# A change to a kernel

A Trainium2 kernel in Tile for eight cores. Each change is traced through the code before it is run; then its result is given, and at the end why.

## The inputs

From the reference program:

~~~python
kernel_name = 'mk_vit_tower_d1_tok_img256_r4_616a53'
~~~

The reference program's inputs, by name, type and shape, before any split over the cores:

~~~text
x: bfloat16 [32, 64, 64, 1]
L0_tok_p_w: bfloat16 [32, 3]
L0_tok_p_b: bfloat16 [32]
L0_tok_fw: bfloat16 [4, 2, 32, 32, 12, 12, 2]
L0_tok_w1_w: bfloat16 [4, 32, 32]
L0_tok_w1_b: bfloat16 [4, 32]
L0_tok_w2_w: bfloat16 [4, 32, 32]
L0_tok_w2_b: bfloat16 [4, 32]
L0_tok_q1_w: bfloat16 [4, 32]
L0_tok_q1_b: bfloat16 [4]
L0_tok_q2_w: bfloat16 [1, 4]
L0_tok_q2_b: bfloat16 [1]
L0_attn_Wq: bfloat16 [64, 512]
L0_attn_bq: bfloat16 [512]
L0_attn_Wk: bfloat16 [64, 512]
L0_attn_bk: bfloat16 [512]
L0_attn_Wv: bfloat16 [64, 512]
L0_attn_bv: bfloat16 [512]
L0_attn_Wu: bfloat16 [512, 64]
L0_attn_bu: bfloat16 [64]
L0_ffn_Wq_pk: bfloat16 [64, 512]
L0_ffn_pk_keys: bfloat16 [2, 64, 8, 32]
L0_ffn_Wq: bfloat16 [64, 512]
L0_ffn_keys_table: bfloat16 [32768, 64]
L0_ffn_values_table: bfloat16 [32768, 64]
L0_ffn_Wo: bfloat16 [512, 64]
~~~

## The kernel

This version passes the check below.

~~~python
import ml_dtypes
import numpy as np
import concourse.bass as bass
from concourse import mybir
F = mybir.ActivationFunctionType
OP = mybir.AluOpType
AX = mybir.AxisListType
BF = mybir.dt.bfloat16
HF = mybir.dt.float16
FP = mybir.dt.float32
def input_shard_spec():
    return {"x": (("core_a", "core_b", "hbm"), None, None, None)}
def V(t, p0, pn, off, dims):
    b = t[p0:p0 + pn]
    return bass.AP(b.tensor, b.offset + off, [list(b.ap[0])] + [list(d) for d in dims])
def _dft():
    n = np.arange(64)
    th = 2 * np.pi / 64
    kx = np.r_[0:12, 52:64]
    ky = np.arange(12)
    cyy, syy = np.cos(th * np.outer(n, ky)) / 8, np.sin(th * np.outer(n, ky)) / 8
    cxx, sxx = np.cos(th * np.outer(n, kx)) / 8, np.sin(th * np.outer(n, kx)) / 8
    wy = np.where(ky == 0, 1.0, 2.0)
    FY = np.zeros((2, 64, 2, 12, 2))
    for o in range(2):
        FY[o, :, o, :, 0] = cyy
        FY[o, :, o, :, 1] = -syy
    FY = FY.reshape(128, 48)
    IX = np.zeros((12, 2, 2, 2, 2, 2, 64))
    for h in range(2):
        for b in range(2):
            C, S = cxx[:, h * 12:h * 12 + 12].T, sxx[:, h * 12:h * 12 + 12].T
            IX[:, h, b, 0, 0, b] = C
            IX[:, h, b, 1, 0, b] = -S
            IX[:, h, b, 0, 1, b] = S
            IX[:, h, b, 1, 1, b] = C
    IX = np.concatenate([IX.reshape(96, 256), np.zeros((1, 256))])
    IX[96, :128] = 0.125
    IY = np.zeros((2, 16, 4, 2, 4, 32))
    FN = np.zeros((4, 32, 2, 4, 12, 2))
    for o in range(4):
        for u in range(2):
            IY[0, :12, o, u, o] = (cyy.T * wy[:, None])[:, 32 * u:32 * u + 32]
            IY[1, :12, o, u, o] = (-syy.T * wy[:, None])[:, 32 * u:32 * u + 32]
            FN[o, :, u, o, :, 0] = cyy[32 * u:32 * u + 32]
            FN[o, :, u, o, :, 1] = -syy[32 * u:32 * u + 32]
    IY = IY.reshape(128, 256)
    FN = FN.reshape(128, 192)
    FX = np.zeros((2, 64, 2, 2, 12, 2, 2))
    for h in range(2):
        for b in range(2):
            C, S = cxx[:, h * 12:h * 12 + 12], sxx[:, h * 12:h * 12 + 12]
            FX[b, :, 0, h, :, b, 0] = C
            FX[b, :, 0, h, :, b, 1] = -S
            FX[b, :, 1, h, :, b, 0] = S
            FX[b, :, 1, h, :, b, 1] = C
    FX = FX.reshape(128, 192)
    lin = np.linspace(0.0, 1.0, 64).astype(np.float32).astype(np.float64)
    gx = np.broadcast_to(lin[:, None], (64, 64))
    gy = gx.T
    CG = np.zeros((4, 32, 2, 3, 12, 2, 2))
    for s, g in ((1, gx), (2, gy), (3, np.ones((64, 64)))):
        z = np.fft.fft2(g, norm="ortho")
        for h in range(2):
            for a in range(3):
                for j in range(4):
                    zz = z[kx[h * 12:h * 12 + 12], 4 * a + j]
                    CG[j, s, h, a, :, :, 0] = zz.real[:, None]
                    CG[j, s, h, a, :, :, 1] = zz.imag[:, None]
    CG = CG.reshape(128, 288)
    I128 = np.eye(128)
    D32 = np.tile(np.eye(32), (4, 1))
    SO = np.zeros((32, 4, 4, 32))
    for o in range(4):
        SO[:, o, o] = 1.0
    SO = SO.reshape(128, 128)
    LG = np.repeat(np.eye(32), 4, axis=0)
    return dict(FY=FY, IX=IX, IY=IY, FX=FX, CG=CG, I128=I128, D32=D32, FN=FN, SO=SO, LG=LG)
def _pack16():
    d = _dft()
    cols, off, o = [], {}, 0
    for k in ("I128", "FY", "FX", "CG", "IX", "IY", "FN", "D32", "SO", "LG"):
        m = np.zeros((128, d[k].shape[1]), np.float16)
        m[:d[k].shape[0]] = d[k].astype(np.float16)
        off[k] = o
        o += m.shape[1]
        cols.append(m)
    return np.ascontiguousarray(np.concatenate(cols, 1)), off
def _pack32():
    lin = np.linspace(0.0, 1.0, 64).astype(np.float32)
    i = np.tile(np.arange(64), 2)
    m = np.zeros((128, 128 + 64 + 3), np.float32)
    m[:, :128] = np.eye(128)
    m[:, 128:192] = lin[None]
    m[:, 192] = lin[i]
    m[:, 193] = (i > 0)
    m[:, 194] = -1.0 * (np.arange(128) % 64 >= 48)
    return m
def _packb():
    i = np.tile(np.arange(64), 2)[:, None]
    j = np.arange(64)[None]
    m = np.zeros((128, 256), np.float32)
    m[:, :64] = np.where(j >= i, -1e30, 0.0)
    m[:, 64:128] = np.where(j <= i, 0.0, -1e30)
    m[:, 128:] = np.eye(128)
    return m
def _packsel():
    m = np.zeros((2, 2, 8, 8, 2, 64), np.float32)
    for b in range(2):
        for p in range(8):
            m[:, b, p, p, b] = 1.0
    return m.reshape(32, 1024).astype(ml_dtypes.bfloat16)
def kernel(tc, ins, outs):
    _body(tc, ins, outs, None)
def _body(tc, ins, outs, dbg):
    from contextlib import ExitStack
    nc = tc.nc
    out = outs[0]
    PSUM = bass.MemoryType.PSUM
    p16, O16 = _pack16()
    c16_d = nc.inline_tensor(p16, name="c16")
    c32_d = nc.inline_tensor(_pack32(), name="c32")
    cb_d = nc.inline_tensor(_packb(), name="cbf")
    sel_d = nc.inline_tensor(_packsel(), name="sel")
    mm = nc.tensor.matmul
    def tap(name, ap):
        if dbg is not None and name in dbg:
            nc.gpsimd.dma_start(out=dbg[name], in_=ap)
    EG = mybir.EngineType
    def after(eng):
        for i in reversed(nc.cur_bb.bb.instructions):
            if i.engine == eng and "DMA" not in type(i).__name__:
                return tc.issue_after(i)
        raise RuntimeError("no instruction")
    flip = [0]
    def evac(out_, in_, eng=None):
        if eng is None:
            flip[0] ^= 1
            eng = "a" if flip[0] else "v"
        if eng == "a":
            nc.scalar.copy(out_, in_)
        elif eng == "v":
            nc.vector.tensor_copy(out_, in_)
        else:
            nc.gpsimd.tensor_copy(out_, in_)
    es = ExitStack()
    with es:
        cst = es.enter_context(tc.tile_pool(name="cst", bufs=1))
        tokes = es.enter_context(ExitStack())
        fwp = tokes.enter_context(tc.tile_pool(name="fwp", bufs=2))
        tk = tokes.enter_context(tc.tile_pool(name="tk", bufs=1))
        xs = cst.tile([128, 2, 64], BF, name="xs")
        c16 = cst.tile([128, p16.shape[1]], HF, name="c16t")
        c32 = cst.tile([128, 195], FP, name="c32t")
        cb = cst.tile([128, 256], BF, name="cbt")
        pcat = tk.tile([32, 32], BF, name="pcat")
        w1n = tk.tile([128, 32], BF, name="w1n")
        w2n = tk.tile([128, 32], BF, name="w2n")
        w2k = tk.tile([32, 4, 32], BF, name="w2k")
        q1T = tk.tile([32, 4], BF, name="q1T")
        b1r = tk.tile([128, 4, 32], BF, name="b1r")
        b2r = tk.tile([64, 4], BF, name="b2r")
        b2s = tk.tile([64, 4], FP, name="b2s")
        bsum = tk.tile([32, 5], BF, name="bsum")
        qbc = cst.tile([128, 9], BF, name="qbc")
        fws = []
        def load_fw(l, mid=None):
            t = fwp.tile([128, 9216], BF, name="fw", tag="fw")
            for h in range(2):
                src = ins["L0_tok_fw"][l, h].rearrange("i o x y c -> i (o x y c)")
                nc.sync.dma_start(out=t[64 * h:64 * h + 32, :], in_=src)
                if mid and h == 0:
                    mid()
                nc.sync.dma_start(out=t[64 * h + 32:64 * h + 64, 0:9215], in_=src[:, 1:9216])
            fws.append(t)
        nc.vector.memset(pcat[:], 0.0)
        nc.sync.dma_start(out=xs[:], in_=ins["x"][:, :, :, :].rearrange("(bp b2) x y c -> (b2 x) bp (y c)", bp=2))
        with nc.allow_non_contiguous_dma(reason="tiny"):
            nc.scalar.dma_start(out=pcat[:, 0:3], in_=ins["L0_tok_p_w"][:, :])
            nc.scalar.dma_start(out=pcat[:, 3:4], in_=ins["L0_tok_p_b"][:].rearrange("(p o) -> p o", o=1))
        def early():
            nc.sync.dma_start(out=c16[:], in_=c16_d[:, :])
            nc.sync.dma_start(out=w1n[:], in_=ins["L0_tok_w1_w"].rearrange("l o i -> (l o) i"))
            nc.sync.dma_start(out=w2n[:], in_=ins["L0_tok_w2_w"].rearrange("l o i -> (l o) i"))
        load_fw(0, early)
        nc.scalar.preload_act_table(F.Exp)
        with nc.allow_non_contiguous_dma(reason="tiny"):
            nc.gpsimd.dma_start(out=b1r[96:97, :, :], in_=ins["L0_tok_w1_b"].rearrange("(u l) o -> u l o", u=1))
            for g in range(2):
                nc.gpsimd.dma_start(out=b2r[32 * g:32 * g + 32, :], in_=ins["L0_tok_w2_b"].rearrange("l o -> o l"))
            nc.gpsimd.dma_start(out=w2k[:], in_=ins["L0_tok_w2_w"].rearrange("l o i -> o l i"))
            nc.gpsimd.dma_start(out=q1T[:], in_=ins["L0_tok_q1_w"].rearrange("m i -> i m"))
        nc.gpsimd.dma_start(out=c32[:], in_=c32_d[:, :])
        nc.gpsimd.dma_start(out=cb[:], in_=cb_d[:, :])
        with nc.allow_non_contiguous_dma(reason="tiny"):
            nc.gpsimd.dma_start(out=bsum[:, 0:4], in_=ins["L0_tok_w2_b"].rearrange("l o -> o l"))
            nc.gpsimd.dma_start(out=bsum[:, 4:5], in_=ins["L0_tok_p_b"][:].rearrange("(p o) -> p o", o=1))
            nc.gpsimd.dma_start(out=qbc[:, 0:4], in_=ins["L0_tok_q1_b"][:].partition_broadcast(128))
            nc.gpsimd.dma_start(out=qbc[:, 4:8], in_=ins["L0_tok_q2_w"].rearrange("u m -> (u m)").partition_broadcast(128))
            nc.gpsimd.dma_start(out=qbc[:, 8:9], in_=ins["L0_tok_q2_b"][:].partition_broadcast(128))
        load_fw(1)
        o_ = lambda k, w, p0=0, pn=128, e=0: c16[p0:p0 + pn, O16[k] + e:O16[k] + e + w]
        I16 = o_("I128", 128)
        I32 = c32[:, 0:128]
        Ib = cb[:, 128:256]
        wqkv = cst.tile([65, 3, 512], BF, name="wqkv")
        wu = cst.tile([128, 4, 64], BF, name="wu")
        bu = cst.tile([1, 64], BF, name="bu")
        wpk = cst.tile([64, 8, 2, 32], BF, name="wpk")
        wfq = cst.tile([64, 512], BF, name="wfq")
        wo = cst.tile([128, 4, 64], BF, name="wo")
        kn = cst.tile([64, 2, 256], BF, name="kn")
        def load_weights():
            for i, n in enumerate("qkv"):
                nc.sync.dma_start(out=wqkv[0:64, i, :], in_=ins["L0_attn_W" + n][:, :])
                nc.sync.dma_start(out=wqkv[64:65, i, :], in_=ins["L0_attn_b" + n][:].rearrange("(u e) -> u e", u=1))
            nc.sync.dma_start(out=wu[:], in_=ins["L0_attn_Wu"].rearrange("(k p) e -> p k e", p=128))
            nc.sync.dma_start(out=bu[:], in_=ins["L0_attn_bu"][:].rearrange("(u e) -> u e", u=1))
            for p in range(2):
                nc.sync.dma_start(out=wpk[:, :, p, :], in_=ins["L0_ffn_Wq_pk"][:, p * 256:p * 256 + 256].rearrange("e (h d) -> e h d", h=8))
            nc.sync.dma_start(out=wfq[:], in_=ins["L0_ffn_Wq"][:, :])
            nc.sync.dma_start(out=wo[:], in_=ins["L0_ffn_Wo"].rearrange("(k p) e -> p k e", p=128))
            nc.sync.dma_start(out=kn[:], in_=ins["L0_ffn_pk_keys"].rearrange("p k h d -> k p (h d)"))
        ones = cst.tile([1, 128], BF, name="ones")
        nc.gpsimd.memset(ones[:], 1.0)
        zt = cst.tile([128, 256], HF, name="zt")
        nc.gpsimd.memset(zt[:], 0.0)
        mhalf = cst.tile([128, 2], FP, name="mhalf")
        nc.gpsimd.memset(mhalf[:], -0.5)
        tabA = cst.tile([128, 6, 2, 32, 64], BF, name="tabA")
        K0s = cst.tile([128, 2, 64], BF, name="K0s")
        K0P = cst.tile([128, 2, 2, 128], BF, name="K0P")
        K1X = cst.tile([128, 2, 16, 64], BF, name="K1X")
        KB = cst.tile([64, 8, 2, 64], BF, name="KB")
        KP = cst.tile([128, 8, 8, 128], BF, name="KP")
        KS = cst.tile([128, 8, 2, 128], BF, name="KS")
        Q = [cst.tile([128, 256], HF, name="Q%d" % h) for h in range(8)]
        def load_tab(t, h, hs):
            for i, n in enumerate(("keys", "values")):
                for b in range(2):
                    src = ins["L0_ffn_%s_table" % n][h * 4096:(h + 1) * 4096, :].rearrange(
                        "(i b k) d -> b i (k d)", b=2, k=32)[b]
                    nc.sync.dma_start(out=V(t, 64 * b, 64, (hs * 2 + i) * 2048, [[1, 2048]]), in_=src)
        def prep_keys():
            nc.gpsimd.memset(KB[:], 0.0)
            nc.gpsimd.memset(K0P[:], 0.0)
            nc.gpsimd.memset(KS[32:64], 0.0)
            nc.gpsimd.tensor_copy(V(KS, 32, 32, 0, [[64, 32], [1, 32]]), V(c16, 32, 32, O16["D32"], [[0, 32], [1, 32]]))
            nc.gpsimd.memset(KS[64:66], 0.0)
            nc.gpsimd.memset(V(KS, 64, 2, 32, [[64, 32], [1, 32]]), 1.0)
            for p in range(2):
                for hg in range(2):
                    ps = bank()
                    mm(ps[:, 0:64], lhsT=kn[:, p, hg * 128:hg * 128 + 128], rhs=I16[0:64, 0:64], start=True, stop=True)
                    if p == 0:
                        evac(K0s[:, hg], ps[:, 0:64], "v")
                        for c in range(2):
                            for hl in range(2):
                                nc.gpsimd.tensor_copy(V(K0P, 0, 128, hg * 256 + c * 128 + 32 + hl * 16, [[64, 2], [8, 2], [1, 8]]),
                                                      V(K0s, 0, 128, hg * 64 + c * 8, [[16, 2], [32, 2], [1, 8]]))
                    else:
                        evac(K1X[:, hg, 0], ps[:, 0:64], "v")
                        nc.gpsimd.tensor_copy(K1X[:, hg, 1:16], V(K1X, 0, 128, hg * 1024, [[0, 15], [1, 64]]))
            for hh in range(4):
                hs = slice(32 * hh, 32 * hh + 32)
                for g in range(2):
                    nc.sync.dma_start(out=V(KP, 64 * g, 32, hh * 1024, [[4096, 2], [1, 1024]]), in_=K1X[hs].rearrange("d g r i -> d g (r i)"))
                nc.sync.dma_start(out=V(KB, 0, 32, hh * 128, [[512, 2], [1, 64]]), in_=K0s[hs])
                nc.sync.dma_start(out=V(KB, 32, 32, hh * 128 + 64, [[512, 2], [1, 64]]), in_=K1X[hs, :, 0, :])
                nc.sync.dma_start(out=V(KS, 0, 32, hh * 256, [[1024, 2], [1, 256]]), in_=K0P[hs].rearrange("d g c m -> d g (c m)"))
        H = tk.tile([128, 3, 12, 4, 2, 4, 2], HF, name="H")
        X1 = tk.tile([128, 2, 8, 16, 4], HF, name="X1")
        Y = tk.tile([128, 2, 2, 12, 32], HF, name="Y")
        nc.vector.memset(Y[:], 0.0)
        W1B = tk.tile([128, 4, 4, 32], BF, name="W1B")
        WE = tk.tile([128, 4, 32], BF, name="WE")
        WEN = tk.tile([128, 4, 32], BF, name="WEN")
        w2p = tk.tile([128, 4, 32], BF, name="w2p")
        w1p = tk.tile([128, 4, 32], BF, name="w1p")
        coef = tk.tile([128, 4, 8, 4], FP, name="coef")
        BASE = tk.tile([128, 2, 4, 64], FP, name="BASE")
        BS = tk.tile([128, 2, 2, 4, 64], HF, name="BS")
        pq = tokes.enter_context(tc.tile_pool(name="pq", bufs=1, space=PSUM))
        pp = tokes.enter_context(tc.tile_pool(name="pp", bufs=7, space=PSUM))
        bank = lambda: pp.tile([128, 512], FP, name="pb", tag="pb")
        ps = bank()
        xh = tk.tile([128, 128], HF, name="xh")
        nc.vector.tensor_copy(xh[:], xs[:].rearrange("p a b -> p (a b)"))
        mm(ps[:, 0:128], lhsT=xh[:], rhs=I16, start=True, stop=True)
        xT = tk.tile([128, 128], HF, name="xT")
        evac(xT[:], ps[:, 0:128], "a")
        ps = bank()
        mm(ps[:, 0:48], lhsT=xT[:], rhs=o_("FY", 48), start=True, stop=True)
        evac(Y[:, :, :, :, 0], ps[:, 0:48].rearrange("p (b k c) -> p b c k", b=2, k=12), "a")
        nc.vector.memset(H[:], 0.0)
        nc.vector.memset(W1B[:], 0.0)
        nc.vector.memset(X1[:], 0.0)
        ps = bank()
        pc4 = tk.tile([32, 4, 32], BF, name="pc4")
        nc.vector.tensor_copy(pc4[:], V(pcat, 0, 32, 0, [[0, 4], [1, 32]]))
        mm(ps[:, 0:32], lhsT=pc4[:].rearrange("p j i -> p (j i)"), rhs=I16[0:32, 0:32], start=True, stop=True)
        evac(WE[:, 3, :], ps[:, 0:32], "v")
        nc.vector.tensor_copy(w2p[:], V(w2n, 0, 128, 0, [[0, 4], [1, 32]]))
        nc.vector.tensor_copy(w1p[:], V(w1n, 0, 128, 0, [[0, 4], [1, 32]]))
        ps = bank()
        mm(ps[:, 0:128], lhsT=w2p[:].rearrange("p j i -> p (j i)"), rhs=I16, start=True, stop=True)
        evac(WE[:, 0:3, :], ps[:, 0:96].rearrange("p (l i) -> p l i", l=3), "v")
        nc.vector.tensor_scalar(WEN[:], WE[:], -1.0, None, op0=OP.mult)
        ps = bank()
        mm(ps[:, 0:128], lhsT=w1p[:].rearrange("p j i -> p (j i)"), rhs=I16, start=True, stop=True)
        for j in range(4):
            evac(W1B[32 * j:32 * j + 32, :, j, :], ps[32 * j:32 * j + 32, 0:128].rearrange("p (l o) -> p l o", l=4), "v")
        def stepD(first):
            Z = tk.tile([128, 2, 3, 12, 4, 2], HF, name="Z", tag="Z", bufs=2)
            for bp in range(2):
                ps = bank()
                for a in range(3):
                    for ci in range(2):
                        mm(V(ps, 0, 128, a * 48, [[144, 2], [1, 48]]),
                           lhsT=V(Y, 0, 128, bp * 768 + ci * 384 + a * 128, [[1, 128]]),
                           rhs=o_("FX", 96, e=96 * ci), start=(ci == 0), stop=(ci == 1))
                zo = V(Z, 0, 128, bp * 4, [[8, 72], [1, 4]])
                if first:
                    nc.vector.tensor_tensor(zo, ps[:, 0:288].rearrange("p (n k) -> p n k", k=4),
                                            o_("CG", 288).rearrange("p (n k) -> p n k", k=4), op=OP.add)
                else:
                    evac(zo, ps[:, 0:288].rearrange("p (n k) -> p n k", k=4))
            return Z
        def stepE(Z, idx, first):
            for j in range(4):
                ps = bank()
                if not first:
                    for h in range(1, 2):
                        mm(ps[64 * h:64 * h + 64, 0:288], lhsT=I16[64 * h:64 * h + 64, 64 * h:64 * h + 64],
                           rhs=V(H, 64 * h, 64, h * 8 + j * 16, [[64, 36], [1, 8]]),
                           start=True, stop=False, tile_position=(64 * h, 64 * h))
                pj = slice(32 * j, 32 * j + 32)
                for h in range(2):
                    g0, g1 = 64 * h, 64 * h + 32
                    st = first or h == 0
                    mm(ps[g0:g0 + 32, 0:288], lhsT=WE[pj, idx, :], rhs=V(Z, 32 * j, 32, h * 288, [[1, 288]]),
                       start=st, stop=True, tile_position=(32 * j, g0))
                    mm(V(ps, g1, 32, 0, [[2, 144]]), lhsT=WEN[pj, idx, :], rhs=V(Z, 32 * j, 32, h * 288 + 1, [[2, 144]]),
                       start=st, stop=st, tile_position=(32 * j, g1))
                    mm(V(ps, g1, 32, 1, [[2, 144]]), lhsT=WE[pj, idx, :], rhs=V(Z, 32 * j, 32, h * 288, [[2, 144]]),
                       start=st, stop=True, tile_position=(32 * j, g1))
                for h in range(2):
                    Hv = V(H, 64 * h, 64, h * 8 + j * 16, [[64, 36], [1, 8]])
                    pv = ps[64 * h:64 * h + 64, 0:288].rearrange("p (n k) -> p n k", k=8)
                    if h == 0 and not first:
                        nc.vector.tensor_tensor(Hv, pv, Hv, op=OP.add)
                    else:
                        evac(Hv, pv, "va"[h])
        Z = stepD(True)
        stepE(Z, 3, True)
        tap("H0", H[:])
        def qcoef():
            ps = bank()
            mm(ps[:, 0:4], lhsT=w2k[:].rearrange("o l i -> o (l i)"), rhs=q1T[:], start=True, stop=True)
            cc_ = tk.tile([128, 4], FP, name="cc_")
            evac(cc_[:], ps[:, 0:4], "v")
            ce = tk.tile([128, 32, 4], HF, name="ce")
            nc.vector.tensor_tensor(ce[:], V(c16, 0, 128, O16["LG"], [[1, 32], [0, 4]]), V(cc_, 0, 128, 0, [[0, 32], [1, 4]]), op=OP.mult)
            ps = bank()
            mm(ps[:, 0:128], lhsT=o_("SO", 128), rhs=ce[:].rearrange("p a m -> p (a m)"), start=True, stop=True)
            evac(coef[:], ps[:, 0:128].rearrange("p (l s m) -> p l s m", l=4, s=8), "v")
        qf = cst.tile([128, 9], FP, name="qf")
        def base():
            bs1 = tk.tile([32, 1], FP, name="bs1")
            nc.vector.tensor_reduce(bs1[:], bsum[:], axis=AX.X, op=OP.add)
            bs2 = tk.tile([32, 2], BF, name="bs2")
            nc.vector.tensor_copy(bs2[:, 0:1], bs1[:])
            nc.vector.tensor_tensor(bs2[:, 1:2], bs1[:], bs2[:, 0:1], op=OP.subtract)
            ps = bank()
            for k in range(3):
                mm(ps[:, 4 * k:4 * k + 4], lhsT=V(pcat, 0, 32, k, [[0, 128]]), rhs=q1T[:], start=True, stop=True)
            mm(ps[:, 12:16], lhsT=V(bs2, 0, 32, 0, [[0, 128]]), rhs=q1T[:], start=True, stop=False)
            mm(ps[:, 12:16], lhsT=V(bs2, 0, 32, 1, [[0, 128]]), rhs=q1T[:], start=False, stop=True)
            cA = tk.tile([128, 16], FP, name="cA")
            evac(cA[:], ps[:, 0:16], "v")
            nc.vector.tensor_copy(qf[:], qbc[:])
            nc.vector.tensor_tensor(cA[:, 12:16], cA[:, 12:16], qf[:, 0:4], op=OP.add)
            cx = tk.tile([128, 4], FP, name="cx")
            nc.vector.scalar_tensor_tensor(cx[:], cA[:, 4:8], c32[:, 192:193], cA[:, 12:16], op0=OP.mult, op1=OP.add)
            for m in range(4):
                t = tk.tile([128, 64], FP, name="bt", tag="bt", bufs=2)
                nc.vector.tensor_scalar(t[:], c32[:, 128:192], cA[:, 8 + m:9 + m], cx[:, m:m + 1], op0=OP.mult, op1=OP.add)
                for bp in range(2):
                    nc.vector.scalar_tensor_tensor(BASE[:, bp, m, :], xs[:, bp, :], cA[:, m:m + 1], t[:], op0=OP.mult, op1=OP.add)
            nc.gpsimd.tensor_copy(BS[:, 0], BASE[:])
            nc.gpsimd.tensor_tensor(BS[:, 1], BASE[:], BS[:, 0], op=OP.subtract)
        with after(EG.DVE):
            qcoef()
        qacc = pq.tile([128, 2, 256], FP, name="qacc")
        with after(EG.PE):
            mm(qacc[:].rearrange("p a b -> p (a b)"), lhsT=I16, rhs=V(zt, 0, 128, 0, [[0, 2], [1, 256]]), start=True, stop=False)
        qrs, rrs = [], []
        def qmm(l):
            for og in range(8):
                for bp in range(2):
                    for half in range(2):
                        mm(qacc[:, bp, half * 128:half * 128 + 128], lhsT=rrs[l][:, bp, half, og, :],
                           rhs=qrs[l][:, og].rearrange("p m y -> p (m y)"), start=False, stop=False)
        nc.gpsimd.tensor_scalar(b2s[:], b2r[:], 64.0, None, op0=OP.mult)
        for l in range(4):
            nc.gpsimd.tensor_scalar(V(X1, 96, 1, 0, [[512, 2], [64, 8], [1, 4]]), V(b1r, 96, 1, l * 32, [[0, 2], [4, 8], [1, 4]]),
                                    64.0, None, op0=OP.mult)
            QR = tk.tile([128, 8, 4, 32], HF, name="QR", tag="QR", bufs=2)
            nc.gpsimd.tensor_tensor(QR[:].rearrange("p a m y -> p (a m) y"),
                                    V(c16, 0, 128, O16["D32"], [[0, 32], [1, 32]]),
                                    V(coef, 0, 128, l * 32, [[1, 32], [0, 32]]), op=OP.mult)
            qrs.append(QR)
            W = fws[l]
            G = tk.tile([128, 2, 36, 2, 4], HF, name="G", tag="G", bufs=2)
            for k, (q0, qn) in enumerate(((0, 32), (32, 4))):
                ps = bank()
                for q in range(q0, q0 + qn):
                    a, x = divmod(q, 12)
                    for j in range(4):
                        mm(ps[32 * j:32 * j + 32, (q - q0) * 16:(q - q0) * 16 + 16],
                           lhsT=V(W, 0, 128, x * 24 + a * 8 + j * 2, [[288, 32]]),
                           rhs=V(H, 0, 128, q * 64 + j * 16, [[1, 16]]), start=True, stop=True, tile_position=(0, 32 * j))
                for bp in range(2):
                    evac(G[:, bp, q0:q0 + qn].rearrange("p q h k -> p (q h) k"), V(ps, 0, 128, bp * 4, [[8, 2 * qn], [1, 4]]), "av"[bp])
            if l == 0:
                load_weights()
            if l + 2 < 4:
                load_fw(l + 2)
            if l == 1:
                for g in range(2):
                    nc.sync.dma_start(out=KP[64 * g + 32:64 * g + 64, :, :, :].rearrange("r h p i -> r h (p i)"),
                                      in_=bass.AP(sel_d, 0, [[1024, 32], [0, 8], [1, 1024]]))
            if l >= 2:
                for h in range(3):
                    load_tab(tabA, (l - 2) * 3 + h, (l - 2) * 3 + h)
            if l == 2:
                with after(EG.DVE):
                    prep_keys()
            if l < 3:
                for g in range(2):
                    hd = V(H, 32 * g, 32, g, [[2, 4]])
                    nc.gpsimd.tensor_scalar(hd, hd, b2s[32 * g:32 * g + 32, l:l + 1], None, op0=OP.add)
            for bp in range(2):
                ps = bank()
                for a in range(3):
                    mm(ps[0:96, 128 * a:128 * a + 128], lhsT=V(G, 0, 128, bp * 288 + a * 96, [[1, 96]]),
                       rhs=W1B[:, l].rearrange("p j o -> p (j o)"), start=True, stop=True)
                evac(X1[0:96, bp, :, 0:12, :], ps[0:96, 0:384].rearrange("p (k g o) -> p g k o", k=12, g=8), "av"[bp])
            T = tk.tile([128, 2, 8, 128], HF, name="T", tag="T", bufs=1)
            for bp in range(2):
                for oq in range(2):
                    ps = bank()
                    for o in range(4):
                        og = oq * 4 + o
                        for c in range(2):
                            mm(ps[64 * c:64 * c + 64, o * 128:o * 128 + 128],
                               lhsT=X1[:, bp, og].rearrange("p k o -> p (k o)"),
                               rhs=o_("IX", 128, e=128 * c), start=True, stop=True, tile_position=(0, 64 * c))
                    evac(T[:, bp, oq * 4:oq * 4 + 4, :], ps[:].rearrange("p (o x) -> p o x", o=4), "av"[oq])
            Rr = tk.tile([128, 2, 2, 8, 128], HF, name="R", tag="R", bufs=2)
            rrs.append(Rr)
            for bp in range(2):
                for oq in range(2):
                    for half in range(2):
                        ps = bank()
                        mm(ps[:], lhsT=o_("IY", 128, e=128 * half), rhs=T[:, bp, oq * 4:oq * 4 + 4, :].rearrange("p o x -> p (o x)"),
                           start=True, stop=True)
                        ro = Rr[:, bp, half, oq * 4:oq * 4 + 4, :].rearrange("p o x -> p (o x)")
                        if half == 0:
                            nc.scalar.activation(ro, ps[:], F.Relu)
                        else:
                            nc.vector.tensor_scalar(ro, ps[:], 0.0, None, op0=OP.max)
            if l == 0:
                tap("R0", Rr[:])
            if l < 3:
                for bp in range(2):
                    for oq in range(2):
                        ps = bank()
                        for o in range(4):
                            for half in range(2):
                                mm(ps[:, o * 96:o * 96 + 96], lhsT=Rr[:, bp, half, oq * 4 + o, :], rhs=o_("FN", 96, e=96 * half),
                                   start=(half == 0), stop=(half == 1))
                        evac(Y[:, bp, :, :, oq * 16:oq * 16 + 16], V(ps, 0, 128, 0, [[1, 2], [2, 12], [24, 16]]))
                Z = stepD(False)
                stepE(Z, l, False)
                if l == 0:
                    tap("H1", H[:])
            if l > 0:
                qmm(l - 1)
            if l == 3:
                for bp in range(2):
                    for half in range(2):
                        for v in range(2):
                            mm(qacc[:, bp, half * 128:half * 128 + 128], lhsT=I16,
                               rhs=V(BS, 0, 128, v * 512 + bp * 256 + half * 32, [[64, 4], [1, 32]]), start=False, stop=False)
            if l == 1:
                with after(EG.DVE):
                    base()
        qmm(3)
        mm(qacc[:].rearrange("p a b -> p (a b)"), lhsT=I16, rhs=V(zt, 0, 128, 0, [[0, 2], [1, 256]]), start=False, stop=True)
        h0 = cst.tile([128, 2, 64], FP, name="h0")
        hm = cst.tile([128, 4, 2, 64], FP, name="hm")
        for bp in range(2):
            nc.scalar.activation(hm[:, :, bp, :].rearrange("p m (h y) -> p h m y", h=2),
                                 qacc[:, bp, :].rearrange("p (h m y) -> p h m y", m=4, h=2), F.Relu)
        nc.vector.tensor_scalar(h0[:], hm[:, 0], qf[:, 4:5], qf[:, 8:9], op0=OP.mult, op1=OP.add)
        for m in range(1, 4):
            nc.vector.scalar_tensor_tensor(h0[:], hm[:, m], qf[:, 4 + m:5 + m], h0[:], op0=OP.mult, op1=OP.add)
        for b in range(2):
            tap("h0%d" % b, h0[:, b, :])
        tokes.close()
        def layernorm(src, nT):
            ag = sm.tile([128, 2, 2], FP, name="ag", tag="ag")
            for bp in range(2):
                st = sm.tile([128, 6], FP, name="st", tag="st")
                nc.vector.bn_stats(st[:], src[:, bp, :])
                nc.vector.bn_aggr(ag[:, bp, :], st[:])
            rs = sm.tile([128, 2], FP, name="rs", tag="rs")
            ve = sm.tile([128, 2], FP, name="ve", tag="ve")
            nc.vector.tensor_scalar(ve[:], ag[:, :, 1], 1e-5, None, op0=OP.add)
            nc.gpsimd.tensor_tensor(rs[:], ve[:], mhalf[:], op=OP.pow)
            for bp in range(2):
                nn = sm.tile([128, 64], HF, name="nn", tag="nn")
                nc.vector.tensor_scalar(nn[:], src[:, bp, :], ag[:, bp, 0:1], rs[:, bp:bp + 1], op0=OP.subtract, op1=OP.mult)
                ps = pm.tile([128, 512], FP, name="pm", tag="pm")
                mm(ps[0:64, 0:128], lhsT=nn[:], rhs=I16, start=True, stop=True)
                evac(nT[0:64, bp * 128:bp * 128 + 128], ps[0:64, 0:128], "av"[bp])
        h2 = cst.tile([128, 2, 64], FP, name="h2")
        with tc.tile_pool(name="sm", bufs=2) as sm, tc.tile_pool(name="at", bufs=1) as at, \
                tc.tile_pool(name="pm", bufs=4, space=PSUM) as pm, \
                tc.tile_pool(name="psc", bufs=2, space=PSUM) as psc:
            pbank = lambda: pm.tile([128, 512], FP, name="pm", tag="pm")
            nT = at.tile([65, 256], HF, name="nT")
            nc.gpsimd.memset(nT[64:65, :], 1.0)
            layernorm(h0, nT)
            qk = at.tile([128, 2, 4, 256], HF, name="qk")
            for hp in range(0, 4, 2):
                for i in range(2):
                    ps = pbank()
                    for u in range(2):
                        mm(ps[:, u * 256:u * 256 + 256], lhsT=wqkv[:, i, (hp + u) * 128:(hp + u + 1) * 128], rhs=nT[:], start=True, stop=True)
                    qo = qk[:, i, hp:hp + 2, :].rearrange("p a b -> p (a b)")
                    if i == 0:
                        nc.scalar.mul(qo, ps[:], 0.125)
                    else:
                        evac(qo, ps[:], "v")
            vv = at.tile([128, 2, 512], HF, name="vv")
            sps = []
            for bp in range(2):
                sp = psc.tile([128, 2, 512], FP, name="sp", tag="sp")
                for v in range(2):
                    mm(sp[:, v, 0:256], lhsT=Ib, rhs=V(cb, 0, 128, 0, [[0, 4], [1, 64]]), start=True, stop=False)
                for h in range(8):
                    r = 64 * (h % 2)
                    for b2 in range(2):
                        tsl = slice(bp * 128 + b2 * 64, bp * 128 + b2 * 64 + 64)
                        mm(sp[64 * b2:64 * b2 + 64, h % 2, (h // 2) * 64:(h // 2) * 64 + 64], lhsT=qk[r:r + 64, 0, h // 2, tsl],
                           rhs=qk[r:r + 64, 1, h // 2, tsl], start=False, stop=(h >= 6), tile_position=(r, 64 * b2))
                sps.append(sp)
            ebs, pts = [], {}
            for bp in range(2):
                for v in range(2):
                    mx = sm.tile([128, 4], FP, name="mx", tag="mx", bufs=4)
                    nc.vector.tensor_reduce(mx[:], sps[bp][:, v, 0:256].rearrange("p (h j) -> p h j", h=4), axis=AX.X, op=OP.max, negate=True)
                    eb = sm.tile([128, 4, 64], HF, name="eb", tag="eb", bufs=4)
                    for k in range(4):
                        nc.scalar.activation(eb[:, k, :], sps[bp][:, v, k * 64:k * 64 + 64], F.Exp, bias=mx[:, k:k + 1])
                    ebs.append(eb)
            for bp in range(2):
                ps = pbank()
                mm(ps[:], lhsT=nT[:, bp * 128:bp * 128 + 128], rhs=wqkv[:, 2, :], start=True, stop=True)
                evac(vv[:, bp, :], ps[:], "va"[bp])
            for bp in range(2):
                for v in range(2):
                    eb = ebs[bp * 2 + v]
                    sv = sm.tile([128, 4], FP, name="sv", tag="sv", bufs=4)
                    nc.vector.tensor_reduce(sv[:], eb[:], axis=AX.X, op=OP.add)
                    rv = sm.tile([128, 4], FP, name="rv", tag="rv", bufs=4)
                    nc.vector.reciprocal(rv[:], sv[:])
                    pb = sm.tile([128, 4, 64], HF, name="pbt", tag="pbt", bufs=4)
                    nc.vector.scalar_tensor_tensor(pb[:], eb[:], c32[:, 193:194], V(rv, 0, 128, 0, [[1, 4], [0, 64]]), op0=OP.mult, op1=OP.mult)
                    tp = pbank()
                    for k in range(4):
                        for b2 in range(2):
                            r = 64 * b2
                            mm(tp[r:r + 64, k * 64:k * 64 + 64], lhsT=pb[r:r + 64, k, :], rhs=I16[r:r + 64, r:r + 64],
                               start=True, stop=True, tile_position=(r, r))
                    pt = sm.tile([128, 4, 64], HF, name="pt", tag="pt", bufs=4)
                    evac(pt[:].rearrange("p h i -> p (h i)"), tp[:, 0:256], "a")
                    pts[bp, v] = pt
            OT = at.tile([128, 4, 256], HF, name="OT")
            for bp in range(2):
                op_ = psc.tile([128, 2, 512], FP, name="sp", tag="sp")
                for v in range(2):
                    c = 64 * v
                    for k in range(4):
                        for b2 in range(2):
                            r = 64 * b2
                            mm(op_[c:c + 64, b2, k * 64:k * 64 + 64], lhsT=vv[r:r + 64, bp, (2 * k + v) * 64:(2 * k + v) * 64 + 64],
                               rhs=pts[bp, v][r:r + 64, k, :], start=True, stop=True, tile_position=(r, c))
                for b2 in range(2):
                    evac(OT[:, :, bp * 128 + b2 * 64:bp * 128 + b2 * 64 + 64], op_[:, b2, 0:256].rearrange("p (k t) -> p k t", k=4), "av"[b2])
                fp = pbank()
                mm(fp[:, 0:64], lhsT=ones[:], rhs=bu[:], start=True, stop=False)
                for k in range(4):
                    mm(fp[:, 0:64], lhsT=OT[:, k, bp * 128:bp * 128 + 128], rhs=wu[:, k, :], start=False, stop=(k == 3))
                nc.vector.tensor_tensor(h2[:, bp, :], fp[:, 0:64], h0[:, bp, :], op=OP.add)
            for b in range(2):
                tap("h2%d" % b, h2[:, b, :])
        res = cst.tile([128, 2, 64], BF, name="res")
        with tc.tile_pool(name="sm2", bufs=2) as sm, tc.tile_pool(name="ff", bufs=1) as ff, \
                tc.tile_pool(name="pu", bufs=2, space=PSUM) as pu, tc.tile_pool(name="pk", bufs=1, space=PSUM) as pk, \
                tc.tile_pool(name="pm3", bufs=2, space=PSUM) as pm, tc.tile_pool(name="pt3", bufs=1, space=PSUM) as ptk:
            abank = lambda: pm.tile([128, 512], FP, name="pm", tag="pm")
            tbank = lambda: ptk.tile([128, 512], FP, name="pt", tag="pt")
            n2T = ff.tile([64, 256], HF, name="n2T")
            q2 = ff.tile([64, 8, 256], HF, name="q2")
            tabB = ff.tile([128, 2, 2, 32, 64], BF, name="tabB")
            for h in range(2):
                load_tab(tabB, 6 + h, h)
            QM = [ff.tile([128, 2, 256], HF, name="QM%d" % h) for h in range(8)]
            rz = [ff.tile([128, 2], FP, name="rz%d" % h) for h in range(8)]
            C2 = [ff.tile([128, 2, 2], HF, name="C2%d" % h) for h in range(8)]
            OT = [ff.tile([128, 256], HF, name="OT2%d" % k) for k in range(4)]
            ORD = {EG.PE, EG.Activation, EG.DVE, EG.Pool}
            RECT = [(0, 1, 16), (1, 1, 8), (2, 2, 5), (4, 4, 3), (8, 8, 1)]
            clk = [-100]
            AB, TB = [-200, -200], [-200]
            def grab(B):
                while True:
                    for i, t in enumerate(B):
                        if t <= clk[0]:
                            B[i] = 10 ** 9
                            return i
                    yield 1
            def qproj(h, eng):
                ps = pu.tile([128, 1024], FP, name="up", tag="up")
                for u in range(2):
                    mm(ps[0:64, u * 256:u * 256 + 256], lhsT=wpk[:, h + u].rearrange("e p d -> e (p d)"), rhs=n2T[:], start=True, stop=True)
                for u in range(2):
                    evac(Q[h + u][0:64, :], ps[0:64, u * 256:u * 256 + 256], eng[u])
            def q2proj(h):
                for v in range(0, 4, 2):
                    ps = pu.tile([128, 1024], FP, name="up", tag="up")
                    for u in range(2):
                        mm(ps[0:64, u * 256:u * 256 + 256], lhsT=wfq[:, (h + v + u) * 64:(h + v + u) * 64 + 64], rhs=n2T[:], start=True, stop=True)
                    nc.scalar.mul(q2[0:64, h + v:h + v + 2, :].rearrange("p a b -> p (a b)"), ps[0:64, 0:512], 0.125)
            def topk(h, eng, d1=4, d2=4, d3=1):
                tb = yield from grab(TB)
                ps = tbank()
                for bp in range(2):
                    mm(ps[:, bp * 128:bp * 128 + 128], lhsT=Q[h][0:64, bp * 128:bp * 128 + 128],
                       rhs=KB[:, h].rearrange("p a b -> p (a b)"), start=True, stop=True)
                yield 1
                A = sm.tile([128, 2, 2, 16], FP, name="A", tag="A")
                for w in range(2):
                    ss = [ps[:, w * 128 + p * 64:w * 128 + p * 64 + 64] for p in range(2)]
                    ts = [sm.tile([128, 64], FP, name="tt", tag="tt", bufs=4) for p in range(2)]
                    for p in range(2):
                        nc.vector.max(A[:, w, p, 0:8], ss[p])
                    for p in range(2):
                        nc.vector.match_replace(ts[p][:], A[:, w, p, 0:8], ss[p], -3e38)
                    for p in range(2):
                        nc.vector.max(A[:, w, p, 8:16], ts[p][:])
                    if w == 0:
                        yield 1
                TB[tb] = clk[0] + 1
                Cd = sm.tile([128, 2, 54], FP, name="Cd", tag="Cd")
                o = 0
                for (r0, rn, sn) in RECT:
                    eng.tensor_tensor(V(Cd, 0, 128, o, [[54, 2], [sn, rn], [1, sn]]),
                                            V(A, 0, 128, r0, [[32, 2], [1, rn], [0, sn]]),
                                            V(A, 0, 128, 16, [[32, 2], [0, rn], [1, sn]]), op=OP.add)
                    o += rn * sn
                yield d1
                Vt = sm.tile([128, 2, 16], FP, name="Vt", tag="Vt")
                ts = [sm.tile([128, 54], FP, name="t2", tag="t2", bufs=4) for w in range(2)]
                for w in range(2):
                    nc.vector.max(Vt[:, w, 0:8], Cd[:, w, :])
                for w in range(2):
                    nc.vector.match_replace(ts[w][:], Vt[:, w, 0:8], Cd[:, w, :], -3e38)
                for w in range(2):
                    nc.vector.max(Vt[:, w, 8:16], ts[w][:])
                c = sm.tile([128, 2], FP, name="c", tag="c")
                nc.vector.scalar_tensor_tensor(c[:], Vt[:, :, 0], -60.0, Vt[:, :, 15], op0=OP.add, op1=OP.max)
                eng.tensor_scalar(c[:], c[:], -1.0, -0.0015, op0=OP.mult, op1=OP.add)
                cs = C2[h]
                eng.tensor_copy(cs[:, :, 0], c[:])
                eng.tensor_tensor(cs[:, :, 1], c[:], cs[:, :, 0], op=OP.subtract)
                ez = sm.tile([128, 2, 16], FP, name="ez", tag="ez")
                eng.tensor_tensor(ez[:], Vt[:], V(c, 0, 128, 0, [[1, 2], [0, 16]]), op=OP.add)
                yield d2
                nc.scalar.activation(ez[:], ez[:], F.Exp)
                tb = yield from grab(TB)
                ct = tbank()
                for bp in range(2):
                    mm(ct[64:66, bp * 128:bp * 128 + 128], lhsT=C2[h][:, bp, :], rhs=I16, start=True, stop=True, tile_position=(0, 64))
                yield d3
                evac(Q[h][64:66, :], ct[64:66, 0:256], "a")
                TB[tb] = clk[0] + 1
                yield d3
                ab = yield from grab(AB)
                sp = abank()
                for c_ in range(2):
                    mm(sp[:, c_ * 256:c_ * 256 + 256], lhsT=KS[0:66, h, c_, :], rhs=Q[h][0:66, :], start=True, stop=True)
                yield d3
                hi = sm.tile([128, 512], HF, name="hi", tag="hi")
                evac(hi[:], sp[:], "a")
                yield d3
                nc.vector.scalar_tensor_tensor(QM[h][:].rearrange("p c t -> p (c t)"), hi[:], c32[:, 194:195], sp[:], op0=OP.mult, op1=OP.add)
                AB[ab] = clk[0] + 1
                z = sm.tile([128, 2], FP, name="z", tag="z")
                nc.vector.tensor_reduce(z[:], ez[:], axis=AX.X, op=OP.add)
                nc.vector.reciprocal(rz[h][:], z[:])
            def attend(h, kv):
                kvs = sm.tile([128, 2, 128], HF, name="kvs", tag="kvs", bufs=4)
                for bp in range(2):
                    if h == 7 and bp == 1:
                        nc.vector.tensor_scalar(kvs[:, bp, :], kv[:, bp * 128:bp * 128 + 128], rz[h][:, bp:bp + 1], None, op0=OP.mult)
                    else:
                        nc.scalar.mul(kvs[:, bp, :], kv[:, bp * 128:bp * 128 + 128], rz[h][:, bp:bp + 1])
                if h == 0:
                    tap("kv0", kvs[:].rearrange("p a b -> p (a b)"))
                yield 1 if h > 5 else 2
                ab = yield from grab(AB)
                ps = abank()
                for bp in range(2):
                    mm(ps[0:64, bp * 128:bp * 128 + 128], lhsT=kvs[:, bp, 0:64], rhs=I16, start=True, stop=True)
                yield 1
                ks = sm.tile([64, 256], HF, name="ks", tag="ks")
                evac(ks[:], ps[0:64, 0:256], "a")
                AB[ab] = clk[0] + 1
                yield 1 if h > 5 else 2
                ab = yield from grab(AB)
                sp = abank()
                mm(sp[:, 0:128], lhsT=Ib, rhs=V(cb, 0, 128, 64, [[0, 2], [1, 64]]), start=True, stop=False)
                for bp in range(2):
                    for b2 in range(2):
                        tsl = slice(bp * 128 + b2 * 64, bp * 128 + b2 * 64 + 64)
                        mm(sp[64 * b2:64 * b2 + 64, bp * 64:bp * 64 + 64], lhsT=q2[:, h, tsl], rhs=ks[:, tsl],
                           start=False, stop=(bp == 1), tile_position=(0, 64 * b2))
                yield 1
                mx = sm.tile([128, 2], FP, name="mx", tag="mx")
                nc.vector.tensor_reduce(mx[:], sp[:, 0:128].rearrange("p (a j) -> p a j", a=2), axis=AX.X, op=OP.max, negate=True)
                yield 1
                eb = sm.tile([128, 2, 64], FP, name="eb", tag="eb")
                sv = sm.tile([128, 2], FP, name="sv", tag="sv")
                for bp in range(2):
                    nc.scalar.activation(eb[:, bp, :], sp[:, bp * 64:bp * 64 + 64], F.Exp, bias=mx[:, bp:bp + 1], accum_out=sv[:, bp:bp + 1])
                AB[ab] = clk[0] + 1
                yield 1
                rv = sm.tile([128, 2], FP, name="rv", tag="rv")
                nc.vector.reciprocal(rv[:], sv[:])
                pb = sm.tile([128, 2, 64], HF, name="pbt", tag="pbt")
                (nc.vector if h == 7 else nc.gpsimd).tensor_tensor(pb[:], eb[:], V(rv, 0, 128, 0, [[1, 2], [0, 64]]), op=OP.mult)
                yield 1 if h > 5 else 3
                ab = yield from grab(AB)
                tp = abank()
                for bp in range(2):
                    for b2 in range(2):
                        r = 64 * b2
                        mm(tp[r:r + 64, bp * 64:bp * 64 + 64], lhsT=pb[r:r + 64, bp, :], rhs=I16[r:r + 64, r:r + 64],
                           start=True, stop=True, tile_position=(r, r))
                yield 1
                pt = sm.tile([128, 2, 64], HF, name="pt", tag="pt")
                evac(pt[:].rearrange("p h i -> p (h i)"), tp[:, 0:128], "a")
                AB[ab] = clk[0] + 1
                yield 1 if h > 5 else 2
                c = 64 * (h % 2)
                for b2 in range(2):
                    r = 64 * b2
                    ab = yield from grab(AB)
                    op = abank()
                    for bp in range(2):
                        mm(op[c:c + 64, bp * 64:bp * 64 + 64], lhsT=kvs[r:r + 64, bp, 64:128], rhs=pt[r:r + 64, bp, :],
                           start=True, stop=True, tile_position=(r, c))
                    yield 1
                    evac(OT[h // 2][c:c + 64, :].rearrange("p (a b t) -> p b a t", a=2, b=2)[:, b2],
                         op[c:c + 64, 0:128].rearrange("p (a t) -> p a t", a=2), "av"[b2])
                    AB[ab] = clk[0] + 1
                    if b2 == 0:
                        yield 1
            live = []
            def spawn(g, now, d=0):
                live.append([now + d, g])
            def tick(now):
                clk[0] = now
                for it in list(live):
                    while it[0] <= now:
                        try:
                            it[0] = max(now, it[0]) + next(it[1])
                        except StopIteration:
                            live.remove(it)
                            break
            def drain():
                t = 10 ** 6
                while live:
                    tick(t)
                    t += 1
            def late(f, *a):
                f(*a)
                return
                yield
            layernorm(h2, n2T)
            qproj(0, "aa")
            for _ in topk(0, nc.vector):
                clk[0] += 1
            t1 = topk(1, nc.gpsimd, 1, 1)
            for _ in range(3):
                clk[0] += 1
                next(t1)
            for h in range(2, 8, 2):
                qproj(h, "aa")
            q2proj(0)
            q2proj(4)
            spawn(t1, -1)
            for h in range(6):
                spawn(topk(h + 2, nc.gpsimd, *((3, 3) if h else (3, 2))), h * 8 - 2 if h else 0)
            pend = []
            kvt = [None]
            def accum(now, h, n, Wt):
                if n == 0:
                    kvt[0] = pk.tile([128, 512], FP, name="kv", tag="kv")
                    mm(kvt[0][:, 0:256], lhsT=I16, rhs=zt[:], start=True, stop=False)
                kv = kvt[0]
                tab, hs = (tabA, h) if h < 6 else (tabB, h - 6)
                for u in range(4):
                    kt = (u // 2) * 16 + (n // 4) * 8 + 2 * (n % 4) + u % 2
                    for bp in range(2):
                        mm(kv[:, bp * 128:bp * 128 + 128], lhsT=Wt[:, u * 256 + bp * 128:u * 256 + bp * 128 + 128],
                           rhs=V(tab, 0, 128, hs * 4096 + kt * 64, [[2048, 2], [1, 64]]), start=False, stop=(n == 7 and u == 3 and bp == 1))
                if n == 7:
                    spawn(attend(h, kv), now)
            hold = [0]
            def flow(now, lag, most=2):
                k = 0
                while len(pend) > lag and now >= hold[0] and k < most:
                    n = pend[0][1]
                    accum(now, *pend.pop(0))
                    k += 1
                    if n == 7:
                        hold[0] = now + 2
                        break
            POOLN = (1, 4, 6)
            DL, LAG = 2, 5
            raw = []
            def gate(h, n, E):
                M = ff.tile([128, 1024], BF, name="M", tag="M", bufs=4)
                nc.vector.tensor_scalar(M[:], E[:], 1.0, None, op0=OP.is_ge)
                Wt = ff.tile([128, 1024], BF, name="Wt", tag="Wt", bufs=LAG + 4)
                (nc.gpsimd if n in POOLN and (h, n) != (7, 6) else nc.vector).tensor_tensor(Wt[:], E[:], M[:], op=OP.mult)
                pend.append((h, n, Wt))
            with tc.manual_schedule(engines=ORD):
                for h in range(8):
                    for n in range(8):
                        now = h * 8 + n
                        E = ff.tile([128, 1024], BF, name="E", tag="E", bufs=8)
                        up = pu.tile([128, 1024], FP, name="up", tag="up")
                        for w in range(2):
                            for g in range(2):
                                mm(up[:, g * 512 + w * 256:g * 512 + w * 256 + 256], lhsT=KP[64 * g:64 * g + 64, h, 2 * (n % 4) + w, :],
                                   rhs=QM[h][64 * g:64 * g + 64, n // 4, :], start=True, stop=True, tile_position=(64 * g, 0))
                        nc.scalar.activation(E[:], up[:], F.Exp)
                        raw.append((h, n, E))
                        if len(raw) > DL:
                            gate(*raw.pop(0))
                        flow(now, LAG)
                        tick(now)
                now = 64
                while raw:
                    gate(*raw.pop(0))
                while pend:
                    flow(now, 0, 1)
                    tick(now)
                    now += 1
                drain()
            for bp in range(2):
                fp = abank()
                for k in range(4):
                    mm(fp[:, 0:64], lhsT=OT[k][:, bp * 128:bp * 128 + 128], rhs=wo[:, k, :], start=(k == 0), stop=(k == 3))
                nc.vector.tensor_tensor(res[:, bp, :], fp[:, 0:64], h2[:, bp, :], op=OP.add)
        ov = out[:, :, :].rearrange("(r bp b2) x y -> (b2 x) r bp y", bp=2, b2=2)
        if dbg is not None:
            nc.sync.dma_start(out=out[0:4].rearrange("(bp b2) x y -> (b2 x) bp y", bp=2), in_=res[:])
            return
        every = cst.tile([128, 8, 128], BF, name="every")
        mine = res[:].rearrange("p a b -> p (a b)")
        with tc.collective(replica_groups=[list(range(8))], shared_outs=[every[:]], sems=1) as cc:
            (recv,) = cc.sems
            cc.remote_dma_broadcast_einops(every[:], mine, remote_sem=recv, repeat="R p f -> S p R f")
            cc.wait_inc(recv, 16, acquire=[every[:]])
        for bp in range(2):
            nc.sync.dma_start(out=ov[:, :, bp, :], in_=every[:, :, bp * 64:bp * 64 + 64])
~~~

## The check

Each version is built for the chip and then run in the instruction-level simulator with its race detector on. The run must end, and the outputs must be finite and agree with the reference within bounds. A version can fail by a data race, a semaphore race, a deadlock, NaN or inf, wrong values, a read of memory that it has not written, or a refusal by the build. The simulator fills memory that was never written with NaN and refuses most reads of bytes that still belong to an earlier tile. Tile gives a tile its slot at its first write; tiles of one tag take their slots in the order in which the code first writes them, while other ready work may be reordered; a deadlock over slots is found when the kernel is built.

## Change 1, to the kernel above

~~~diff
--- before.py
+++ after.py
@@ -802,20 +802,27 @@
                 return
                 yield
             layernorm(h2, n2T)
-            qproj(0, "aa")
-            for _ in topk(0, nc.vector):
-                clk[0] += 1
-            t1 = topk(1, nc.gpsimd, 1, 1)
-            for _ in range(3):
-                clk[0] += 1
-                next(t1)
-            for h in range(2, 8, 2):
-                qproj(h, "aa")
-            q2proj(0)
-            q2proj(4)
-            spawn(t1, -1)
+            def pre():
+                def step(g):
+                    clk[0] += 1
+                    next(g, None)
+                qproj(0, "av")
+                g0, g1 = topk(0, nc.vector), topk(1, nc.gpsimd, 1, 1)
+                step(g0)
+                for h in range(2, 8, 2):
+                    qproj(h, "aa")
+                q2proj(0)
+                q2proj(4)
+                for _ in range(6):
+                    step(g0)
+                step(g1)
+                step(g0)
+                step(g1)
+                step(g0)
+                step(g0)
+                spawn(g1, -1)
             for h in range(6):
-                spawn(topk(h + 2, nc.gpsimd, *((3, 3) if h else (3, 2))), h * 8 - 2 if h else 0)
+                spawn(topk(h + 2, nc.gpsimd, *((3, 3) if h else (2, 2))), h * 8 - 2 if h else 3)
             pend = []
             kvt = [None]
             def accum(now, h, n, Wt):
@@ -851,6 +858,7 @@
                 (nc.gpsimd if n in POOLN and (h, n) != (7, 6) else nc.vector).tensor_tensor(Wt[:], E[:], M[:], op=OP.mult)
                 pend.append((h, n, Wt))
             with tc.manual_schedule(engines=ORD):
+                pre()
                 for h in range(8):
                     for n in range(8):
                         now = h * 8 + n
~~~

### Trace

**Step 1. The hunks.**
- Hunk 1 (after `layernorm(h2, n2T)`): the inline start-up becomes `pre()`. It calls `qproj(0, "av")`, interleaves `topk(0)` and `topk(1)` with the other projections, and spawns `g1`. It touches PSUM tags `up`, `pt` (one slot) and `pm` (two slots), the `sm` tags, `Q`, `q2`, `C2[0]`, `QM[0]` and `rz[0]`.
- Same hunk: head 2's generator changes from `(3, 2)` at tick 0 to `(2, 2)` at tick 3.
- Hunk 2: `pre()` is called inside `tc.manual_schedule(engines=ORD)`, so PE, ACT, DVE and Pool issue its work in the written order.

**Step 2. `qproj(0, "av")`.** Columns 0:256 and 256:512 of one `up` tile share a 2 KiB bank. ACT now evacuates the first and DVE the second. The Trainium skill's PSUM page says that two engines on one bank and quadrant collide, reads against reads included. Does anything order the pair? Both reads are of one tile, and Tile serializes any same-bank pair of two engines within a tensor. The operands are legal: DVE reads fp32 from PSUM and writes fp16 to SBUF `Q[1]`. Closed by that serialization.

**Step 3. Does `pre()` step the generators to completion?** `clk` starts at -100, with `TB=[-200]` and `AB=[-200,-200]`.
- `step(g0)`, clk -99: TB is taken, the `pt` matmuls read `Q[0]` (already written), `yield 1`.
- Projections 2, 4, 6 and both `q2proj` calls: each `up` tile is evacuated before the tile two places later is written.
- Six steps, -98 to -93: w=0; w=1 with `TB=-96` and `Cd`; `Vt` and `ez`; Exp, then `grab(TB)` at -95 succeeds and `ct` is written; evacuation, `TB=-93`; `grab(AB)` at -93 and `sp`.
- `step(g1)`, -92: TB -93 is free, and `Q[1]` is written. `step(g0)`, -91: `hi`. `step(g1)`, -90: w=0. `step(g0)`, -89: `QM[0]`, `AB[0]=-88`, `rz[0]`, end. The last `step(g0)` returns None through `next(g, None)`.

So `QM[0]` is complete before the first `up` matmul. `g1` stands after w=0, holding TB at 10**9.

**Step 4. Can the single `pt` slot deadlock?** With a fixed engine order, a tile whose first write precedes the old tile's last access in the code can wait for ever, if that access depends on the write or on work behind it. g0's `ct` follows the w=1 reads of its `ps`. g1's `ps` follows g0's evacuation into `Q[0][64:66]`. Every later taking goes through `grab(TB)`, which spins until the holder has emitted its last access. No reversal occurs.

**Step 5. Is `QM[1]` written before its use at now=8?** The matmuls of a trip precede `tick(now)`, so the deadline is tick 7. `g1`, due at -1, runs: tick 0 w=1, `TB=1`, `Cd`; 1 `Vt`; 2 Exp and `ct`; 3 evacuation, `TB=4`; 4 `sp`; 5 `hi`; 6 `QM[1]`. In time by one tick.

**Step 6. Is `QM[2]` ready by tick 15, with the later start?** Tick 3: g1 is earlier in `live` and sets `TB=4`, so head 2 spins. Tick 4: `ps`; 5 w=0; 6 w=1, `TB=7`; plus d1=2: 8 `Vt`; plus d2=2: 10 Exp. Head 3, spawned at 6, takes TB at 7 and sets `TB=10` at 9, so head 2 obtains it at 10. Then 11 evacuation, 12 AB, 13 `hi`, 14 `QM[2]`. One tick of margin. No attend holds AB yet: head 0's last `accum` falls at 14, and `attend(0)` first grabs at 16.

**Step 7. Does the shift make a later head late?**
- Head 3: w=1 at 9, `Vt` at 12, Exp at 15. Head 4 holds TB from 14 and sets `TB=17` at 16, so head 3 takes `ct` at 17, evacuates at 18, takes AB at 19 and writes `QM[3]` at 21. Needed by 23.
- Head 4: `Vt` 19, Exp 22, AB 24, `QM[4]` 26. Needed by 31.
- Head 5: `ps` 24, `Vt` 29, Exp 32; head 6 holds TB until 33; AB 35, `QM[5]` 37. Needed by 39.
- Head 6: `Vt` 35, Exp 38, AB 40, `QM[6]` 42, by 47. Head 7: `ps` 40, `Vt` 45, Exp 48, AB 50, `QM[7]` 52, by 55.

AB contention: at 19 head 3 and `attend(0)` take one slot each. At 25 `attend(0)` finds both held and gets one at 26. At 35 both slots are free (34 and 35) for head 5. At 36 `attend(1)` waits until 38. The topk generators stand earlier in `live`, so the delays fall on attends. No `QM` is read unwritten.

**Step 8. Does a two-slot tag come to need three tiles?** `ez` lives longest, from the `Vt` step to the last step: head 1 ticks 1–6, head 2 8–14, head 3 12–21, head 4 19–26, head 5 29–37, head 6 35–42, head 7 45–52. At most two overlap: at 19 head 2's is already released. `A` ends at the `Cd` step: head 2 5–6, head 3 8–9, head 4 15–16. In `pre()`, g1's `A` and g0's `A` fit two slots. `tt` needs two tiles at once out of four. `Cd` runs 6–8 and 9–12. `kvs` has four slots for at most about three overlapping attends.

**Step 9. The AB slots in order.** A grab succeeds only after the holder's final access was emitted, so at most two `pm` tiles are open. The final layer's `abank()` calls come after `drain()`.

**Step 10. Space, semaphores, values.** No tile or pool is added. The arithmetic and operands of `topk` are unchanged; only d1 and the start tick differ. Semaphores remain Tile's, and the collective is untouched.

**Step 11. Forecast.** No fault was found. The riskiest new access is the `up` matmul at now=16 reading `QM[2]`, written by head 2 only at tick 14. The `(2, 2)` delays together with `TB[tb] = clk[0] + 1` close it. The new ACT and DVE reads of one bank are closed by Tile's serialization. The version is expected to pass, with some doubt left for the build's ordering of the relocated start-up.

Verdict before the run: it passes the check (chance of passing: 91 in 100).

### Result

The version passed the check.

## Why change 1 passed

A near version read memory that it had not written, or went out of bounds:

~~~text
concourse.bass_interp.WorkerFailure: Worker process crashed during simulation: 1 (exit code 1), 2 (exit code 1), 3 (exit code 1), 4 (exit code 1), 5 (exit code 1), 6 (exit code 1), 7 (exit code 1), 8 (exit code 1)
Worker 1 raised RuntimeError: Attempt to read data for sbuf tensor QM1_2068 (id: 137) accessed memory that's potentially conflicting with
- fw_789 (line 168, id: 73)
(The other workers' errors are in this exception's `raised`, and on stderr.)
~~~

From that version to this one:

~~~diff
--- before.py
+++ after.py
@@ -823,5 +823,5 @@
                 spawn(g1, -1)
             for h in range(6):
-                spawn(topk(h + 2, nc.gpsimd, *((3, 3) if h else (3, 2))), h * 8 - 2 if h else 0)
+                spawn(topk(h + 2, nc.gpsimd, *((3, 3) if h else (2, 2))), h * 8 - 2 if h else 3)
             pend = []
             kvt = [None]
~~~

The tightest places are `QM[1]` and `QM[2]`, with one tick spare each. Trip now=8 emits the `up` matmuls that read `QM[h]` before `tick(now)`, so head 1 must write `QM[1]` by tick 7. `pre()` leaves `g1` after its w=0 step, still holding the one `TB` slot.

In this version head 2 starts at tick 3. `g1` does w=1 at 0 (`TB=1`), `Vt` at 1, takes `TB` for `ct` at 2, evacuates at 3, issues `sp` at 4, `hi` at 5 and writes `QM[1]` at 6.

The near version spawned head 2 at 0 with `(3, 2)`. Head 2 spins at 0, takes `TB` at 1 before `g1` returns for `ct`, and frees it at 3 with `TB=4`. `g1` then takes `ct` at 4 and reaches `QM[1]` at 8, after the trip-8 matmuls. The message fits: a read of `QM1_2068` met bytes still belonging to `fw_789`. It names no reader, but the only reads of `QM[h]` in the code are those `up` matmuls.

The start tick `if h else 3` keeps head 2 off the slot, and `d1` of 2 keeps `QM[2]` at tick 14, inside its limit of 15. In the kernel before the change, `t1` had already done w=1, so the same early start gave `QM[1]` at 7. The rule comes from the check: the simulator refuses most reads of bytes that still belong to an earlier tile. A simulator pass settles nothing about the chip.

The trace in hindsight. Step 5 decided it, with step 6 for head 2: recounted, `QM[1]` at 6 against 7 and `QM[2]` at 14 against 15. Later heads recount to 21, 26, 37, 42 and 52. Step 6 is false on one point: it puts `g1` earlier in `live` than head 2. The `for h in range(6)` loop spawns heads 2 to 7 before `pre()` is called and spawns `g1`, so `g1` stands after them. No tick changes: at 3 head 2 runs first, finds the slot still held and spins, `g1` then sets `TB=4`, and head 2 takes the slot at 4. Step 11 called `QM[2]` the riskiest read, with one tick spare; `QM[1]` has one too, and it was the one that the near version broke. The result settles the doubt over the relocated start-up. Step 8's "about three" overlapping attends was an estimate.

To carry over. When generators share one slot in a fixed emission order, a moved start or delay needs a tick-by-tick count of who takes the slot first, so that each tile is written before the trip that reads it.
